# A change to a kernel

A Trainium2 kernel in raw Bass for eight cores. Each change is traced through the code before it is run; then its result is given, and at the end why.

## The inputs

From the reference program:

~~~python
kernel_name = 'mk_seq_preln_d1_jaxref_1024_888129'
def setup_inputs(seed: int = 0):
    np.random.seed(seed)
    _w = jnp.asarray
    def _L0_attn_setup():
        import jax, jax.numpy as jnp
        import numpy as np
        B, N, DIM = (2, 4096, 1024)
        H, DH, F = (16, 64, 256)
        key = jax.random.key(seed)
        ks = jax.random.split(key, 12)
        s = 1.0 / np.sqrt(DIM)
        inp = {'x': jax.random.normal(ks[0], (B, N, DIM), jnp.float32), 'Wq': jax.random.normal(ks[1], (DIM, H * DH), jnp.float32) * s, 'bq': jax.random.normal(ks[2], (H * DH,), jnp.float32) * 0.02, 'Wk': jax.random.normal(ks[3], (DIM, H * DH), jnp.float32) * s, 'bk': jax.random.normal(ks[4], (H * DH,), jnp.float32) * 0.02, 'Wv': jax.random.normal(ks[5], (DIM, H * DH), jnp.float32) * s, 'bv': jax.random.normal(ks[6], (H * DH,), jnp.float32) * 0.02, 'Wproj': jax.random.normal(ks[7], (H * DH, DIM), jnp.float32) * s, 'bproj': jax.random.normal(ks[8], (DIM,), jnp.float32) * 0.02, 'wq_feat': jax.random.normal(ks[9], (DH, F), jnp.float32) / np.sqrt(DH), 'wk_feat': jax.random.normal(ks[10], (DH, F), jnp.float32) / np.sqrt(DH)}
        return inp
    _L0_attn_in = _L0_attn_setup()
    def _L0_ffn_setup():
        import jax, jax.numpy as jnp
        import numpy as np
        D_MODEL = 1024
        D_FF = 4096
        NUM_EXPERTS = 8
        B, N = (16, 1024)
        key = jax.random.key(seed)
        ks = jax.random.split(key, 7)
        s_in = 1.0 / np.sqrt(D_MODEL)
        s_ff = 1.0 / np.sqrt(D_FF)
        return {'x': jax.random.normal(ks[0], (B, N, D_MODEL), dtype=jnp.float32), 'Wr': jax.random.uniform(ks[1], (D_MODEL, NUM_EXPERTS), jnp.float32, -s_in, s_in), 'br': jax.random.uniform(ks[2], (NUM_EXPERTS,), jnp.float32, -s_in, s_in), 'W1': jax.random.uniform(ks[3], (NUM_EXPERTS, D_MODEL, D_FF), jnp.float32, -s_in, s_in), 'b1': jax.random.uniform(ks[4], (NUM_EXPERTS, D_FF), jnp.float32, -s_in, s_in), 'W2': jax.random.uniform(ks[5], (NUM_EXPERTS, D_FF, D_MODEL), jnp.float32, -s_ff, s_ff), 'b2': jax.random.uniform(ks[6], (NUM_EXPERTS, D_MODEL), jnp.float32, -s_ff, s_ff)}
    _L0_ffn_in = _L0_ffn_setup()
    _d = {
        "L0_attn_x": _L0_attn_in["x"],
        "L0_attn_Wq": _L0_attn_in["Wq"],
        "L0_attn_bq": _L0_attn_in["bq"],
        "L0_attn_Wk": _L0_attn_in["Wk"],
        "L0_attn_bk": _L0_attn_in["bk"],
        "L0_attn_Wv": _L0_attn_in["Wv"],
        "L0_attn_bv": _L0_attn_in["bv"],
        "L0_attn_Wproj": _L0_attn_in["Wproj"],
        "L0_attn_bproj": _L0_attn_in["bproj"],
        "L0_attn_wq_feat": _L0_attn_in["wq_feat"],
        "L0_attn_wk_feat": _L0_attn_in["wk_feat"],
        "L0_ffn_Wr": _L0_ffn_in["Wr"],
        "L0_ffn_br": _L0_ffn_in["br"],
        "L0_ffn_W1": _L0_ffn_in["W1"],
        "L0_ffn_b1": _L0_ffn_in["b1"],
        "L0_ffn_W2": _L0_ffn_in["W2"],
        "L0_ffn_b2": _L0_ffn_in["b2"],
    }
    _x0 = _d["L0_attn_x"]
    _d["L0_attn_x"] = jax.random.normal(jax.random.fold_in(jax.random.key(seed), 1), (8, 8192, 1024), dtype=_x0.dtype)
    del _x0
    return _d
~~~

## The kernel

This version passes the check below. Parts that the changes do not touch are left out, as marked.

~~~python
import contextlib
import numpy as np
import ml_dtypes
import concourse.bass as bass
import concourse.mybir as mybir
from concourse.bass_utils import run_bass_kernel_spmd
F32 = mybir.dt.float32
BF16 = mybir.dt.bfloat16
I32 = mybir.dt.int32
AF = mybir.ActivationFunctionType
ALU = mybir.AluOpType
AXX = mybir.AxisListType.X
N_CORES = 8
SEQ = 8192
D = 1024
H = 16
FD = 256
DFF = 4096
NEXP = 8
TG = 512
NG = SEQ // TG
NSUB = SEQ // 128
NU = 8 * NG
TC = 256
NCT = SEQ // TC
LAG_Q = 7
LAG_N = 10
LAG_P = 18
RING = 11
NSLOT = NU + LAG_P + 4
KB = 1024
SMALL0 = 16512
MAIN0 = 20352
MAIN_END = MAIN0 + 204 * KB
# ... lines 35 to 41 left out
def build_program():
    nc = bass.Bass("TRN2", target_bir_lowering=False)
    x_d = nc.dram_tensor("x", [SEQ, D], F32, kind="ExternalInput")
    wq_d = nc.dram_tensor("wq", [D, D], F32, kind="ExternalInput")
    wk_d = nc.dram_tensor("wk", [D, D], F32, kind="ExternalInput")
    wv_d = nc.dram_tensor("wv", [D, D], F32, kind="ExternalInput")
    wp_d = nc.dram_tensor("wp", [D, D], F32, kind="ExternalInput")
    bc_d = nc.dram_tensor("bcols", [128, 16], F32, kind="ExternalInput")
    bvr_d = nc.dram_tensor("bvrep", [128, D], F32, kind="ExternalInput")
    bpr_d = nc.dram_tensor("bprep", [128, D], F32, kind="ExternalInput")
    wqf_d = nc.dram_tensor("wqf", [128, FD], F32, kind="ExternalInput")
    wkf_d = nc.dram_tensor("wkf", [128, FD], F32, kind="ExternalInput")
    wr_d = nc.dram_tensor("wr", [128, 512], F32, kind="ExternalInput")
    rc_d = nc.dram_tensor("rconst", [128, 24], F32, kind="ExternalInput")
    w1_d = nc.dram_tensor("w1", [NEXP * D, DFF], F32, kind="ExternalInput")
    b1_d = nc.dram_tensor("b1", [NEXP * 128, 32], F32, kind="ExternalInput")
    w2_d = nc.dram_tensor("w2", [NEXP * DFF, D], F32, kind="ExternalInput")
    b2_d = nc.dram_tensor("b2", [NEXP, D], F32, kind="ExternalInput")
    eye_d = nc.dram_tensor("eyebf", [128, 128], BF16, kind="ExternalInput")
    eyef_d = nc.dram_tensor("eyef", [128, 128], F32, kind="ExternalInput")
    out_d = nc.dram_tensor("out", [SEQ, D], F32, kind="ExternalOutput")
    x1_scr = nc.dram_tensor("x1scr", [SEQ, D], F32, kind="Internal")
    xn_scr = nc.dram_tensor("xnscr", [NG, 128, 8, TG], BF16, kind="Internal")
    y_scr = nc.dram_tensor("yscr", [SEQ, D], BF16, kind="Internal")
    ds_scr = nc.dram_tensor("dsscr", [NG, H, TG], F32, kind="Internal")
    di_scr = nc.dram_tensor("discr", [NG, H, TG], F32, kind="Internal")
    ctx = contextlib.ExitStack()
    def at(name, shape, dt, off):
        return nc.alloc_sbuf_tensor_at(name, shape, dt, offset=off)
    small_at = [SMALL0]
    def small(name, shape, dt):
        n = 4 * int(np.prod(shape[1:]))
        t = at(name, shape, dt, small_at[0])
        small_at[0] += (n + 31) // 32 * 32
        assert small_at[0] <= MAIN0
        return t
    def main(name, shape, dt, kb):
        return at(name, shape, dt, MAIN0 + int(kb * KB))
    def sem(name):
        return ctx.enter_context(nc.semaphore(name))
# ... lines 82 to 103 left out
    mvy = small("mvy", [128, 8], F32)
    lnvy = small("lnvy", [128, 4], F32)
    rstdy = small("rstdy", [128, 4], F32)
    wk = main("wk_s", [128, 8, D], BF16, 0)
    wv = main("wv_s", [128, 8, D], BF16, 16)
    wq = main("wq_s", [128, 8, D], BF16, 32)
    wp = main("wp_s", [128, 8, D], BF16, 48)
# ... lines 111 to 118 left out
    dinvb = main("dinvb", [128, 8, TG], F32, 0)
    attT = [main(f"attT{i}", [128, 8, TG], BF16, 16 + 8 * i) for i in range(2)]
    qT = main("qT", [128, 8, TG], BF16, 80)
    xb = [main(f"xb{i}", [128, D], F32, 88 + 4 * i) for i in range(8)]
    wr = main("wr_s", [128, 512], F32, 120)
    qp = [main(f"qp{i}", [128, 2048], BF16, 128.25 + 4 * i) for i in range(RING)]
# ... lines 125 to 127 left out
    wqf = main("wqf_s", [128, FD], BF16, b0 + 0.25)
    wkf = main("wkf_s", [128, FD], BF16, b0 + 0.75)
    ctxT = main("ctxT", [128, 32, 64], BF16, b0 + 1.25)
    ks = main("ks", [128, 32, 32], BF16, b0 + 5.25)
    bprep = main("bprep_s", [128, D], F32, b0 + 7.25)
    dsb = main("dsb", [128, TG], F32, b0 + 11.25)
    dre = main("dre", [64, 64], F32, b0 + 13.25)
    drr = main("drr", [64, 64], F32, b0 + 13.5)
# ... lines 136 to 143 left out
    PF = [ctx.enter_context(nc.psum_tensor(f"pf{i}", [128, 1024], F32)) for i in range(2)]
    PK = ctx.enter_context(nc.psum_tensor("pk", [128, 512], F32))
    PV = ctx.enter_context(nc.psum_tensor("pv", [128, 512], F32))
    PC = ctx.enter_context(nc.psum_tensor("pc", [128, 512], F32))
    PT = ctx.enter_context(nc.psum_tensor("pt", [128, 512], F32))
    PTb = [b.bitcast(BF16) for b in (PT[:, :], PC[:, :], PF[1][:, 0:512], PF[1][:, 512:1024])]
    PD = PF[1][:, 0:512]
    PR = [PC[:, :], PF[1][:, 512:1024]]
    P1 = [PF[0][:, 0:256], PF[0][:, 512:768], PF[1][:, 0:256], PF[1][:, 512:768]]
    P2 = [PK[:, :], PV[:, :], PC[:, :], PT[:, :]]
    s_eye = sem("s_eye")
# ... lines 155 to 174 left out
    s_kmm = sem("s_kmm")
    s_kev = sem("s_kev")
    s_vmm = sem("s_vmm")
    s_vev = sem("s_vev")
    s_kf = sem("s_kf")
    s_kexp = sem("s_kexp")
# ... lines 181 to 183 left out
    s_cfin = sem("s_cfin")
    s_xnl = [sem(f"s_xnl{i}") for i in range(2)]
    s_qmm = sem("s_qmm")
    s_qev = sem("s_qev")
    s_qf = sem("s_qf")
    s_qexp = sem("s_qexp")
    s_dmm = sem("s_dmm")
    s_dadd = sem("s_dadd")
    s_dst = sem("s_dst")
    s_dld = sem("s_dld")
    s_drc = sem("s_drc")
    s_dist = sem("s_dist")
    s_dbc = [sem(f"s_dbc{i}") for i in range(2)]
    s_n = sem("s_n")
    s_att = sem("s_att")
# ... lines 199 to 201 left out
    s_x1 = sem("s_x1")
    s_x1st = [sem(f"s_x1st{i}") for i in range(8)]
    s_vy = sem("s_vy")
    s_rstdy = sem("s_rstdy")
    s_yaff = sem("s_yaff")
    s_ysm = sem("s_ysm")
    s_wr = sem("s_wr")
    s_yst = [sem(f"s_yst{i}") for i in range(8)]
# ... lines 210 to 214 left out
    s_gw1 = [sem(f"s_gw1_{i}") for i in range(5)]
# ... lines 216 to 221 left out
    s_oc = sem("s_oc")
    s_ost = [sem(f"s_ost{i}") for i in range(3)]
    N_CONST = 3
    def sp_prog(sp):
        def load_xa(n):
            if n >= 8:
                sp.wait_ge(s_aff, n - 7)
            sp.dma_start(out=xa[n % 8][:, :], in_=x_d[n * 128:(n + 1) * 128, :]
                         ).then_inc(s_xa[n % 8], 16)
        def load_xn(g):
            sp.wait_ge(s_xst[g % 2], 16 * (NG // 2))
            if g < 2:
                sp.wait_ge(s_vmm, 8 * (NG - 1 + g))
            else:
                sp.wait_ge(s_qmm, 8 * (g - 1))
            sp.dma_start(out=xnT[g % 2][:, :, :], in_=xn_scr[g]).then_inc(s_xnl[g % 2], 16)
        sp.dma_start(out=eye[:, :], in_=eye_d[:, :]).then_inc(s_eye, 16)
        for n in range(4):
            load_xa(n)
        sp.dma_start(out=bcols[:, :], in_=bc_d[:, :]).then_inc(s_bc, 16)
        sp.wait_ge(s_wk[1], 16)
        sp.dma_start(out=bvrep[:, :], in_=bvr_d[:, :]).then_inc(s_bv, 16)
# ... lines 244 to 248 left out
        sp.dma_start(out=bprep[:, :], in_=bpr_d[:, :]).then_inc(s_const, 16)
        sp.dma_start(out=eyef[:, :], in_=eyef_d[:, :]).then_inc(s_const, 16)
        sp.dma_start(out=rc[:, :], in_=rc_d[:, :]).then_inc(s_const, 16)
# ... lines 252 to 268 left out
        load_xn(0)
        load_xn(1)
        for u in range(NSLOT + 1):
            if u % 4 == 1 and 0 <= (u - 5) // 4 < 2 * NG:
                hf = (u - 5) // 4
                g, r0 = hf // 2, 2 * (hf % 2)
                sp.wait_ge(s_dadd, hf + 1)
                for r in (r0, r0 + 1):
                    sp.dma_start(out=ds_scr[g, 4 * r:4 * r + 4, :], in_=dsb[r:128:32, :]
                                 ).then_inc(s_dst, 16)
                sp.wait_ge(s_dst, 32 * (hf + 1))
                sp.dma_start(out=dre[:, :], in_=ds_scr[g, 4 * r0:4 * r0 + 8, :]
                             .rearrange("h (a b) -> (h a) b", b=64)).then_inc(s_dld, 16)
            if u % 4 == 3 and 0 <= (u - 7) // 4 < 2 * NG:
                hf = (u - 7) // 4
                g, h0 = hf // 2, 8 * (hf % 2)
                sp.wait_ge(s_drc, hf + 1)
                sp.dma_start(out=di_scr[g, h0:h0 + 8, :].rearrange("h (a b) -> (h a) b", b=64),
                             in_=drr[:, :]).then_inc(s_dist, 16)
                sp.wait_ge(s_dist, 16 * (hf + 1))
                if hf == 0:
                    sp.wait_ge(s_kmm, NU)
                if hf >= 2:
                    sp.wait_ge(s_att, 4 * (hf - 1))
                for par in range(2):
                    sp.dma_start(out=dinvb[64 * par:64 * par + 64, h0 // 2:h0 // 2 + 4, :],
                                 in_=di_scr[g, h0 + par:h0 + 8:2, :].partition_broadcast(64)
                                 ).then_inc(s_dbc[hf % 2], 16)
            if u % 8 == 1 and 2 <= (u + 15) // 8 < NG:
                load_xn((u + 15) // 8)
            if u % 2 == 1 and 0 <= (u - 11) // 2 < NSUB:
                n = (u - 11) // 2
                if n < 8:
                    sp.wait_ge(s_cfin, 8)
                else:
                    sp.wait_ge(s_yaff, n - 7)
                    sp.wait_ge(s_x1st[n % 8], 16 * (n // 8))
                sp.dma_start(out=xb[n % 8][:, :], in_=x_d[n * 128:(n + 1) * 128, :]
                             ).then_inc(s_xb[n % 8], 16)
            if u % 2 == 0 and 0 <= (u - LAG_P - 2) // 2 < NSUB:
                n = (u - LAG_P - 2) // 2
                sp.wait_ge(s_x1, 2 * n + 2)
                sp.dma_start(out=x1_scr[n * 128:(n + 1) * 128, :], in_=xb[n % 8][:, :]
                             ).then_inc(s_x1st[n % 8], 16)
            w = u - LAG_P - 6
            if w >= 0 and w % 4 < 2 and w // 4 < NSUB // 2:
                n = 2 * (w // 4) + w % 4
                sp.wait_ge(s_yaff, n + 1)
                sp.dma_start(out=y_scr[n * 128:(n + 1) * 128, :], in_=y[n % 8][:, :]
                             ).then_inc(s_yst[n % 8], 16)
            if u == 3:
                sp.wait_ge(s_cfin, 8)
                sp.dma_start(out=wr[:, :], in_=wr_d[:, :]).then_inc(s_wr, 16)
            if u == NU + 4:
                sp.wait_ge(s_qmm, NU)
                sp.wait_ge(s_qf, 2 * NU)
                for t in range(3):
                    load_yt(sp, t)
                for n in range(3):
                    load_x1(sp, n)
        for t in range(NCT):
            if t + 3 < NCT:
                sp.wait_ge(s_f1, F1_DONE[t])
# ... lines 332 to 341 left out
    def load_yt(sp, t):
        for n in (2 * t, 2 * t + 1):
            sp.wait_ge(s_yst[n % 8], 16 * (n // 8 + 1))
        sp.dma_start_transpose(out=ytc[t % 3][:, :, :], in_=y_scr[t * TC:(t + 1) * TC, :]
                               ).then_inc(s_ytc[t % 3], 16)
    def load_x1(sp, n):
        sp.wait_ge(s_x1st[n % 8], 16 * (n // 8 + 1))
        sp.dma_start(out=x1c[n % 3][:, :], in_=x1_scr[n * 128:(n + 1) * 128, :]
                     ).then_inc(s_x1c[n % 3], 16)
    def act_prog(act):
        n_ln = [0]
        def rstd_of(s_var, n_var, var, ln, out, s_out):
            act.wait_ge(s_var, n_var)
            act.activation(ln, var, AF.Ln, bias=epscol[:, :], scale=1.0).then_inc(s_ln, 1)
            n_ln[0] += 1
            act.wait_ge(s_ln, n_ln[0])
            act.activation(out, ln, AF.Exp, bias=0.0, scale=-0.5).then_inc(s_out, 1)
        def rstd_0(s):
            rstd_of(s_va, s + 1, mv[0][:, 2 * s + 1:2 * s + 2], lnv[0][:, s:s + 1],
                    rstd[0][:, s:s + 1],
                    s_rstd)
        def rstd_a(g):
            rstd_of(s_va, 4 * (g + 1), mv[g % 2][:, 1:8:2], lnv[g % 2][:, 0:4],
                    rstd[g % 2][:, 0:4], s_rstd)
        def rstd_y(j):
            s = 2 * (j % 2)
            rstd_of(s_vy, 2 * (j + 1), mvy[:, 2 * s + 1:2 * s + 4:2], lnvy[:, s:s + 2],
                    rstdy[:, s:s + 2], s_rstdy)
        def t_ev(g, p):
            n, s, half = 8 * g + p, p // 2, p % 2
            act.wait_ge(s_tp, n + 1)
            act.activation(xnT[g][:, 4 * half:4 * half + 4, s * 128:(s + 1) * 128],
                           PTb[n % 4][:, 0:512].rearrange("p (c t) -> p c t", t=128),
                           AF.Copy).then_inc(s_tev, 1)
        def k_ev(g, p):
            act.wait_ge(s_kmm, 8 * g + p + 1)
            act.activation(kT[:, p, :], PK[:, :], AF.Identity, bias=bkc[:, p:p + 1], scale=1.0
                           ).then_inc(s_kev, 1)
        def k_exp(g, p):
            n = 8 * g + p
            for par in range(2):
                act.wait_ge(s_kf, 2 * n + par + 1)
                if par == 0 and n >= 2:
                    act.wait_ge(s_ctx, n - 1)
                act.activation(kp[p % 2][:, par, :], PF[par][:, :], AF.Exp).then_inc(s_kexp, 1)
        def q_ev(n):
            act.wait_ge(s_qmm, n + 1)
            act.activation(qT[:, n % 8, :], PK[:, :], AF.Identity,
                           bias=bqc[:, n % 8:n % 8 + 1], scale=1.0).then_inc(s_qev, 1)
        def q_exp(u, fc):
            act.wait_ge(s_qf, 2 * u + fc + 1)
            if fc == 0 and u >= RING:
                act.wait_ge(s_n, u - RING + 1)
            act.activation(qp[u % RING][:, fc * 1024:(fc + 1) * 1024], PF[0][:, :], AF.Exp
                           ).then_inc(s_qexp, 1)
        act.wait_ge(s_ms, 1)
        act.activation(warm[:, :], epscol[:, :], AF.Ln, bias=epscol[:, :], scale=1.0)
        for s in range(4):
# ... lines 400 to 408 left out
        for g in range(NG):
            for p in range(8):
# ... lines 411 to 415 left out
                elif p >= 1:
                    if p == 1:
                        act.wait_ge(s_const, 16 * N_CONST)
                    q_ev(p - 1)
                if p == 4 and g + 3 < NG:
                    rstd_a(g + 3)
        for u in range(NSLOT + 1):
            if u < NU:
                q_exp(u, 0)
            if u + LAG_Q < NU:
                q_ev(u + LAG_Q)
            if u < NU:
                q_exp(u, 1)
            w = u - LAG_P - 4
            if w >= 0 and w % 4 == 0 and w < NU:
                rstd_y(w // 4)
        act.wait_ge(s_gb1, 16)
        for n, (t, fc) in enumerate(F1_ORDER):
            act.wait_ge(s_f1, n + 1)
            act.activation(hb[t % 3][:, fc, :], P1[n % 4], AF.Relu, bias=b1selT[:, fc:fc + 1],
                           scale=1.0).then_inc(s_hev, 1)
    def dve_prog(dve):
        n_d = [0]
        def mark(ins):
            n_d[0] += 1
            ins.then_inc(s_d, 1)
            return n_d[0]
# ... lines 443 to 464 left out
        def c_acc(g, p):
            dst = ctxacc[:, p * 512:(p + 1) * 512]
            dve.wait_ge(s_ctx, 8 * g + p + 1)
            if g == 0:
                dve.tensor_copy(dst, PC[0:65, :]).then_inc(s_cev, 1)
            else:
                dve.wait_ge(s_cev, 8 * (g - 1) + p + 1)
                dve.tensor_tensor(dst, PC[0:65, :], dst, ALU.add).then_inc(s_cev, 1)
        def v_ev(g, p):
            s, half = p % 4, p // 4
            if g == 0 and p == 0:
                dve.wait_ge(s_bv, 16)
            dve.wait_ge(s_vmm, 8 * g + p + 1)
            dve.tensor_tensor(v[g % 2][:, s, half * 8:half * 8 + 8, 0:64],
                              PV[:, :].rearrange("p (a b) -> p a b", b=64),
                              bvrep[:, half * 512:half * 512 + 512]
                              .rearrange("p (a b) -> p a b", b=64), ALU.add).then_inc(s_vev, 1)
        def c_fin(p):
            pv = PT[:, 0:260].rearrange("p (a b) -> p a b", b=65)
            dve.wait_ge(s_ctf, p + 1)
            dve.tensor_copy(ctxT[:, 4 * p:4 * p + 4, :], pv[:, :, 0:64])
            dve.tensor_copy(ks[:, 4 * p:4 * p + 4, p // 2], pv[:, :, 64]).then_inc(s_cfin, 1)
        def att(n):
            g, p = n // 8, n % 8
            dve.wait_ge(s_n, n + 1)
            if p % 4 == 0:
                dve.wait_ge(s_dbc[p // 4], 32 * (g + 1))
                if p == 0 and g >= 2:
                    dve.wait_ge(s_pr, 8 * (g - 1))
            dve.tensor_tensor(attT[g % 2][:, p, :], PV[:, :], dinvb[:, p, :], ALU.mult
                              ).then_inc(s_att, 1)
        def d_add(hf):
            dve.wait_ge(s_dmm, 2 * hf + 2)
            if hf >= 1:
                dve.wait_ge(s_dst, 32 * hf)
            dve.tensor_scalar(dsb[:, :], PD, 1e-6, None, ALU.add).then_inc(s_dadd, 1)
        def d_rec(hf):
            dve.wait_ge(s_dld, 16 * (hf + 1))
            if hf >= 1:
                dve.wait_ge(s_dist, 16 * hf)
            dve.reciprocal(drr[:, :], dre[:, :]).then_inc(s_drc, 1)
        def x1_ev(w):
            n, half = w // 2, w % 2
            dve.wait_ge(s_pr, w + 1)
            if half == 0:
                dve.wait_ge(s_xbp, n + 1)
            dst = xb[n % 8][:, half * 512:half * 512 + 512]
            dve.tensor_tensor(dst, PR[w % 2], dst, ALU.add).then_inc(s_x1, 1)
        def stats_y(w):
            n, half = w // 2, w % 2
            s = n % 4
            b = 12 * s
            dve.wait_ge(s_x1, w + 1)
            c = mark(dve.bn_stats(bsty[:, b + 6 * half:b + 6 * half + 6],
                                  xb[n % 8][:, half * 512:half * 512 + 512]))
            if half == 1:
                dve.wait_ge(s_d, c)
                dve.bn_aggr(mvy[:, 2 * s:2 * s + 2],
                            bsty[:, b:b + 12].rearrange("p (a b) -> p a b", b=6)
                            ).then_inc(s_vy, 1)
        def apply_y(n):
            s = n % 4
            dve.wait_ge(s_rstdy, n // 2 + 1)
            if n >= 8:
                dve.wait_ge(s_ysm, (n - 8) // 2 + 1)
                dve.wait_ge(s_yst[n % 8], 16 * (n // 8))
            dve.tensor_scalar(y[n % 8][:, :], xb[n % 8][:, :], mvy[:, 2 * s:2 * s + 1],
                              rstdy[:, s:s + 1], ALU.subtract, ALU.mult).then_inc(s_yaff, 1)
        dve.memset(epscol[:, :], 1e-5).then_inc(s_ms, 1)
        for i in range(2):
            dve.memset(v[i][:, :, :, 64:65], 1.0).then_inc(s_ms, 1)
        dve.memset(ks[:, :, :], 0.0).then_inc(s_ms, 1)
        dve.memset(ones128[:, :], 1.0).then_inc(s_ms, 1)
        dve.memset(ones32[:, :], 1.0).then_inc(s_ms, 1)
# ... lines 539 to 570 left out
        for u in range(NSLOT + 1):
            if u == 0:
                c_acc(NG - 1, 7)
                c_fin(6)
            if u == 1:
                c_fin(7)
            if 0 <= u - LAG_P - 1 < NU:
                stats_y(u - LAG_P - 1)
            w = u - LAG_P - 5
            if w >= 0 and w % 4 < 2 and w // 4 < NSUB // 2:
                apply_y(2 * (w // 4) + w % 4)
            if u % 4 == 3 and 0 <= (u - 7) // 4 < 2 * NG:
                d_rec((u - 7) // 4)
            if 0 <= u - LAG_N < NU:
                att(u - LAG_N)
            if u % 4 == 0 and 0 <= (u - 4) // 4 < 2 * NG:
                d_add((u - 4) // 4)
            if 0 <= u - LAG_P < NU:
                x1_ev(u - LAG_P)
        dve.wait_ge(s_wr, 16)
        dve.wait_ge(s_ysm, NSUB // 2)
        c = mark(dve.scalar_tensor_tensor(dsb[:, :], PT[:, :], 1.0, wr[:, :], ALU.mult,
                                          ALU.mult, accum_out=part[:, :]))
# ... lines 594 to 618 left out
    def pe_prog(pe):
# ... lines 620 to 666 left out
        def k_ctx(g, p):
            n = 8 * g + p
            pe.wait_ge(s_kexp, 2 * n + 2)
            if p == 0:
                pe.wait_ge(s_vev, 8 * (g + 1))
            if n >= 1:
                pe.wait_ge(s_cev, n)
            for par in range(2):
                for s in range(4):
                    i_c = pe.matmul(PC[0:65, par * 256:(par + 1) * 256],
                                    v[g % 2][:, s, 2 * p + par, :],
                                    kp[p % 2][:, par, s * 256:(s + 1) * 256],
                                    start=(s == 0), stop=(s == 3))
            i_c.then_inc(s_ctx, 1)
        def ctx_t(p):
            pe.wait_ge(s_cev, 8 * (NG - 1) + p + 1)
            if p >= 1:
                pe.wait_ge(s_cfin, p)
            for i in range(4):
                c0 = p * 512 + i * 128
                i_t = pe.transpose(PT[:, i * 65:(i + 1) * 65], ctxacc[:, c0:c0 + 128],
                                   eyef[0:65, 0:65])
            i_t.then_inc(s_ctf, 1)
        def q_proj(n):
            g, p = n // 8, n % 8
            if p == 0:
                pe.wait_ge(s_xnl[g % 2], 16 * (g // 2 + 1))
            if n == 0:
                pe.wait_ge(s_wq, 16)
                pe.wait_ge(s_kev, NU)
            else:
                pe.wait_ge(s_qev, n)
            for dc in range(8):
                i_q = pe.matmul(PK[:, :], wq[:, dc, p * 128:(p + 1) * 128],
                                xnT[g % 2][:, dc, :], start=(dc == 0), stop=(dc == 7))
            i_q.then_inc(s_qmm, 1)
        def q_feat(u, fc):
            if fc == 0:
                pe.wait_ge(s_qev, u + 1)
            if u == 0 and fc == 0:
                pe.wait_ge(s_kexp, 2 * NU)
            else:
                pe.wait_ge(s_qexp, 2 * u + fc)
            for par in range(2):
                i_f = pe.matmul(PF[0][:, par * 512:(par + 1) * 512],
                                wqf[64 * par:64 * par + 64, fc * 128:(fc + 1) * 128],
                                qT[64 * par:64 * par + 64, u % 8, :], start=True, stop=True)
            i_f.then_inc(s_qf, 1)
        def num(n):
            p = n % 8
            if n == 0:
                pe.wait_ge(s_cfin, 8)
                pe.wait_ge(s_vev, NU)
            else:
                pe.wait_ge(s_att, n)
            pe.wait_ge(s_qexp, 2 * n + 2)
            for fc in range(2):
                for par in range(2):
                    c0 = fc * 1024 + par * 512
                    i_n = pe.matmul(PV[64 * par:64 * par + 64, :],
                                    ctxT[:, 4 * p + 2 * par + fc, :],
                                    qp[n % RING][:, c0:c0 + 512], start=(fc == 0),
                                    stop=(fc == 1))
            i_n.then_inc(s_n, 1)
        def den(i):
            hf, k = i // 2, i % 2
            if i < 4:
                pe.wait_ge(s_cfin, 2 * i + 2)
            if k == 0 and hf >= 1:
                pe.wait_ge(s_dadd, hf)
            pe.wait_ge(s_qexp, 2 * (2 * i + 2))
            for fc in range(2):
                for j in range(4):
                    pair, par = 2 * i + j // 2, j % 2
                    c0 = fc * 1024 + par * 512
                    i_d = pe.matmul(PD[32 * j:32 * j + 32, :],
                                    ks[:, 4 * (pair % 8) + 2 * par + fc, :],
                                    qp[pair % RING][:, c0:c0 + 512],
                                    start=(k == 0 and fc == 0), stop=(k == 1 and fc == 1))
            i_d.then_inc(s_dmm, 1)
        def proj(w):
            g, s, half = w // 8, (w % 8) // 2, w % 2
            if w % 8 == 0:
                pe.wait_ge(s_att, 8 * (g + 1))
            if w == 0:
                pe.wait_ge(s_wp, 16)
            if w >= 2:
                pe.wait_ge(s_x1, w - 1)
            for dc in range(8):
                i_p = pe.matmul(PR[w % 2], attT[g % 2][:, dc, s * 128:(s + 1) * 128],
                                wp[:, dc, half * 512:half * 512 + 512],
                                start=(dc == 0), stop=(dc == 7))
            i_p.then_inc(s_pr, 1)
        def y_sum(j):
            pe.wait_ge(s_yaff, 2 * j + 2)
            if j == 0:
                pe.wait_ge(s_ms, 6)
            for half in range(2):
                for k in range(2):
                    r0 = 32 * (half + 2 * k)
                    i_s = pe.matmul(PT[r0:r0 + 32, :], ones32[:, :],
                                    y[(2 * j + k) % 8][:, half * 512:half * 512 + 512],
                                    start=(j == 0), stop=(j == NSUB // 2 - 1))
            i_s.then_inc(s_ysm, 1)
# ... lines 771 to 797 left out
                    ctx_t(p - 2)
        pe.wait_ge(s_wqf, 16)
        for u in range(NSLOT):
            if u < NU:
                q_feat(u, 0)
            if u == 0:
                k_ctx(NG - 1, 7)
                ctx_t(6)
            if u == 1:
                ctx_t(7)
            if u + LAG_Q < NU:
                q_proj(u + LAG_Q)
            if u < NU:
                q_feat(u, 1)
            if 0 <= u - LAG_N < NU:
                num(u - LAG_N)
            if u % 2 == 0 and 2 <= u < NU + 2:
                den((u - 2) // 2)
            if 0 <= u - LAG_P < NU:
                proj(u - LAG_P)
            w = u - LAG_P - 7
            if w >= 0 and w % 4 == 0 and w // 4 < NSUB // 2:
                y_sum(w // 4)
# ... lines 821 to 839 left out
        for b, (c0, cw) in enumerate(W1_BLOCKS):
# ... lines 841 to 861 left out
    def pool_prog(pool):
# ... lines 863 to 880 left out
        for n in range(NSUB):
            pool.wait_ge(s_xb[n % 8], 16 * (n // 8 + 1))
            pool.tensor_tensor(xb[n % 8][:, :], xb[n % 8][:, :], bprep[:, :], ALU.add
                               ).then_inc(s_xbp, 1)
        pool.wait_ge(s_rdve, 2)
        pool.tensor_copy(eseli[:, :], esel[:, :]).then_inc(s_idx, 1)
        pool.wait_ge(s_idx, 1)
        e = pool.value_load(eseli[0:1, 0:1])
        pool.dma_start(out=b1selT[:, :],
                       in_=b1_d.rearrange("(e p) f -> p e f", p=128)[:, bass.ds(e, 1), :]
                       ).then_inc(s_gb1, 16)
        for i in range(8):
            pool.wait_ge(s_x1st[i], 16 * (NSUB // 8))
        w1_src = w1_d.rearrange("(k p) f -> p k f", p=128)
        w2_src = w2_d.rearrange("(k p) c -> p k c", p=128)
        for b, (c0, cw) in enumerate(W1_BLOCKS):
            pool.dma_start(out=w1[:, :, c0:c0 + cw],
                           in_=w1_src[:, bass.ds(e * 8, 8), c0:c0 + cw]
                           ).then_inc(s_gw1[b], 16)
        pool.dma_start(out=b2rep[:, :],
                       in_=b2_d[bass.ds(e, 1), :].partition_broadcast(128)
                       ).then_inc(s_gb2, 16)
        for i in range(8):
            pool.wait_ge(s_yst[i], 16 * (NSUB // 8))
        for q, (f0, f1e) in enumerate(W2_BLOCKS):
            dst = w2a[:, f0:f1e, :] if f1e <= 18 else w2b[:, f0 - 18:f1e - 18, :]
# ... lines 907 to 916 left out
_NC_CACHE = {}
def _get_nc():
    if "nc" not in _NC_CACHE:
        _NC_CACHE["nc"] = build_program()
    return _NC_CACHE["nc"]
# ... lines 922 to 926 left out
    def c(a):
        return np.ascontiguousarray(np.asarray(a, dtype=f32))
    def rows(a):
        return np.ascontiguousarray(np.broadcast_to(c(a).reshape(1, -1), (128, a.size)))
    x = c(L0_attn_x)
    wqf = np.ascontiguousarray(np.concatenate([c(L0_attn_wq_feat)] * 2, axis=0))
# ... lines 933 to 959 left out
    for core in range(N_CORES):
# ... lines 961 to 964 left out
def kernel(**inputs):
    nc = _get_nc()
    in_maps = _stage_inputs(**inputs)
    res = run_bass_kernel_spmd(nc, in_maps, core_ids=list(range(N_CORES)))
    out = np.stack([np.asarray(r["out"], dtype=np.float32) for r in res.results], axis=0)
    return out
~~~

## The check

Each version is built for the chip and then run in the instruction-level simulator with its race detector on. The run must end, and the outputs must be finite and agree with the reference within bounds. A version can fail by a data race, a semaphore race, a deadlock, NaN or inf, wrong values, a read of memory that it has not written, or a refusal by the build. The simulator fills memory that was never written with NaN and refuses most reads of bytes that still belong to an earlier tile. The race detector takes semaphore waits and drains, with what follows from them, as order. Queue order serves between TensorE's matmuls and transposes, except in the row-tile case below; on another engine it does not order a compute instruction's write after an earlier compute instruction's read, whatever the distance. It also counts as data races, when nothing orders them, two engines on one PSUM bank and 32-partition quadrant, reads included; two matmuls from different row tiles of one tiling mode into one bank and quadrant; and two Pool instructions in which different Q7 cores both read or both write the same 16 partitions, the cores being counted from each operand's start partition. A wait on an engine's compute instruction covers its earlier compute instructions. Most reads of SBUF or PSUM bytes last written under another tensor's name are refused, padding included.

## Change 1, to the kernel above

~~~diff
--- before.py
+++ after.py
@@ -27,7 +27,8 @@
 LAG_N = 10
 LAG_P = 18
 RING = 11
-NSLOT = NU + LAG_P + 4
+NSLOT = NU + LAG_P + 8
+Y_ACT = range(52, 63)
 KB = 1024
 SMALL0 = 16512
 MAIN0 = 20352
@@ -63,8 +64,7 @@
     x1_scr = nc.dram_tensor("x1scr", [SEQ, D], F32, kind="Internal")
     xn_scr = nc.dram_tensor("xnscr", [NG, 128, 8, TG], BF16, kind="Internal")
     y_scr = nc.dram_tensor("yscr", [SEQ, D], BF16, kind="Internal")
-    ds_scr = nc.dram_tensor("dsscr", [NG, H, TG], F32, kind="Internal")
-    di_scr = nc.dram_tensor("discr", [NG, H, TG], F32, kind="Internal")
+    di_scr = nc.dram_tensor("discr", [2 * NG, 64, 64], F32, kind="Internal")
     ctx = contextlib.ExitStack()
     def at(name, shape, dt, off):
         return nc.alloc_sbuf_tensor_at(name, shape, dt, offset=off)
@@ -104,6 +104,8 @@
     mvy = small("mvy", [128, 8], F32)
     lnvy = small("lnvy", [128, 4], F32)
     rstdy = small("rstdy", [128, 4], F32)
+    nmy = small("nmy", [128, 4], F32)
+    nmry = small("nmry", [128, 4], F32)
     wk = main("wk_s", [128, 8, D], BF16, 0)
     wv = main("wv_s", [128, 8, D], BF16, 16)
     wq = main("wq_s", [128, 8, D], BF16, 32)
@@ -147,8 +149,8 @@
     PC = ctx.enter_context(nc.psum_tensor("pc", [128, 512], F32))
     PT = ctx.enter_context(nc.psum_tensor("pt", [128, 512], F32))
     PTb = [b.bitcast(BF16) for b in (PT[:, :], PC[:, :], PF[1][:, 0:512], PF[1][:, 512:1024])]
-    PD = PF[1][:, 0:512]
-    PR = [PC[:, :], PF[1][:, 512:1024]]
+    PD = PC[:, :]
+    PX = [PV[:, :], PK[:, :]]
     P1 = [PF[0][:, 0:256], PF[0][:, 512:768], PF[1][:, 0:256], PF[1][:, 512:768]]
     P2 = [PK[:, :], PV[:, :], PC[:, :], PT[:, :]]
     s_eye = sem("s_eye")
@@ -189,8 +191,7 @@
     s_qexp = sem("s_qexp")
     s_dmm = sem("s_dmm")
     s_dadd = sem("s_dadd")
-    s_dst = sem("s_dst")
-    s_dld = sem("s_dld")
+    s_dre = sem("s_dre")
     s_drc = sem("s_drc")
     s_dist = sem("s_dist")
     s_dbc = [sem(f"s_dbc{i}") for i in range(2)]
@@ -203,7 +204,9 @@
     s_x1st = [sem(f"s_x1st{i}") for i in range(8)]
     s_vy = sem("s_vy")
     s_rstdy = sem("s_rstdy")
-    s_yaff = sem("s_yaff")
+    s_yd = sem("s_y_dve")
+    s_ya = sem("s_y_act")
+    s_nmr = sem("s_nmr")
     s_ysm = sem("s_ysm")
     s_wr = sem("s_wr")
     s_yst = [sem(f"s_yst{i}") for i in range(8)]
@@ -222,6 +225,13 @@
     s_oc = sem("s_oc")
     s_ost = [sem(f"s_ost{i}") for i in range(3)]
     N_CONST = 3
+    def wait_y(eng, n):
+        if n in Y_ACT:
+            eng.wait_ge(s_ya, n - Y_ACT[0] + 1)
+        elif n < Y_ACT[0]:
+            eng.wait_ge(s_yd, n + 1)
+        else:
+            eng.wait_ge(s_yd, n + 1 - len(Y_ACT))
     def sp_prog(sp):
         def load_xa(n):
             if n >= 8:
@@ -269,43 +279,18 @@
         load_xn(0)
         load_xn(1)
         for u in range(NSLOT + 1):
-            if u % 4 == 1 and 0 <= (u - 5) // 4 < 2 * NG:
-                hf = (u - 5) // 4
-                g, r0 = hf // 2, 2 * (hf % 2)
-                sp.wait_ge(s_dadd, hf + 1)
-                for r in (r0, r0 + 1):
-                    sp.dma_start(out=ds_scr[g, 4 * r:4 * r + 4, :], in_=dsb[r:128:32, :]
-                                 ).then_inc(s_dst, 16)
-                sp.wait_ge(s_dst, 32 * (hf + 1))
-                sp.dma_start(out=dre[:, :], in_=ds_scr[g, 4 * r0:4 * r0 + 8, :]
-                             .rearrange("h (a b) -> (h a) b", b=64)).then_inc(s_dld, 16)
-            if u % 4 == 3 and 0 <= (u - 7) // 4 < 2 * NG:
-                hf = (u - 7) // 4
-                g, h0 = hf // 2, 8 * (hf % 2)
-                sp.wait_ge(s_drc, hf + 1)
-                sp.dma_start(out=di_scr[g, h0:h0 + 8, :].rearrange("h (a b) -> (h a) b", b=64),
-                             in_=drr[:, :]).then_inc(s_dist, 16)
-                sp.wait_ge(s_dist, 16 * (hf + 1))
-                if hf == 0:
-                    sp.wait_ge(s_kmm, NU)
-                if hf >= 2:
-                    sp.wait_ge(s_att, 4 * (hf - 1))
-                for par in range(2):
-                    sp.dma_start(out=dinvb[64 * par:64 * par + 64, h0 // 2:h0 // 2 + 4, :],
-                                 in_=di_scr[g, h0 + par:h0 + 8:2, :].partition_broadcast(64)
-                                 ).then_inc(s_dbc[hf % 2], 16)
             if u % 8 == 1 and 2 <= (u + 15) // 8 < NG:
                 load_xn((u + 15) // 8)
-            if u % 2 == 1 and 0 <= (u - 11) // 2 < NSUB:
-                n = (u - 11) // 2
+            if u % 2 == 1 and 0 <= (u - LAG_P + 8) // 2 < NSUB:
+                n = (u - LAG_P + 8) // 2
                 if n < 8:
                     sp.wait_ge(s_cfin, 8)
                 else:
-                    sp.wait_ge(s_yaff, n - 7)
+                    wait_y(sp, n - 8)
                     sp.wait_ge(s_x1st[n % 8], 16 * (n // 8))
                 sp.dma_start(out=xb[n % 8][:, :], in_=x_d[n * 128:(n + 1) * 128, :]
                              ).then_inc(s_xb[n % 8], 16)
-            if u % 2 == 0 and 0 <= (u - LAG_P - 2) // 2 < NSUB:
+            if u % 2 == 1 and 0 <= (u - LAG_P - 2) // 2 < NSUB:
                 n = (u - LAG_P - 2) // 2
                 sp.wait_ge(s_x1, 2 * n + 2)
                 sp.dma_start(out=x1_scr[n * 128:(n + 1) * 128, :], in_=xb[n % 8][:, :]
@@ -313,19 +298,20 @@
             w = u - LAG_P - 6
             if w >= 0 and w % 4 < 2 and w // 4 < NSUB // 2:
                 n = 2 * (w // 4) + w % 4
-                sp.wait_ge(s_yaff, n + 1)
+                wait_y(sp, n)
                 sp.dma_start(out=y_scr[n * 128:(n + 1) * 128, :], in_=y[n % 8][:, :]
                              ).then_inc(s_yst[n % 8], 16)
             if u == 3:
                 sp.wait_ge(s_cfin, 8)
                 sp.dma_start(out=wr[:, :], in_=wr_d[:, :]).then_inc(s_wr, 16)
-            if u == NU + 4:
-                sp.wait_ge(s_qmm, NU)
-                sp.wait_ge(s_qf, 2 * NU)
-                for t in range(3):
-                    load_yt(sp, t)
-                for n in range(3):
-                    load_x1(sp, n)
+            if u in (NU + 9, NU + 11, NU + 13):
+                if u == NU + 9:
+                    sp.wait_ge(s_qmm, NU)
+                    sp.wait_ge(s_qf, 2 * NU)
+                load_yt(sp, (u - NU - 9) // 2)
+        sp.wait_ge(s_gw1[2], 16)
+        for n in range(3):
+            load_x1(sp, n)
         for t in range(NCT):
             if t + 3 < NCT:
                 sp.wait_ge(s_f1, F1_DONE[t])
@@ -367,6 +353,42 @@
             s = 2 * (j % 2)
             rstd_of(s_vy, 2 * (j + 1), mvy[:, 2 * s + 1:2 * s + 4:2], lnvy[:, s:s + 2],
                     rstdy[:, s:s + 2], s_rstdy)
+        def apply_y(n):
+            s = n % 4
+            c = 2 * (n - Y_ACT[0])
+            act.activation(nmy[:, s:s + 1], mvy[:, 2 * s:2 * s + 1], AF.Copy, bias=0.0,
+                           scale=-1.0).then_inc(s_nmr, 1)
+            act.wait_ge(s_rstdy, n // 2 + 1)
+            act.wait_ge(s_nmr, c + 1)
+            act.activation(nmry[:, s:s + 1], nmy[:, s:s + 1], AF.Identity, bias=0.0,
+                           scale=rstdy[:, s:s + 1]).then_inc(s_nmr, 1)
+            act.wait_ge(s_nmr, c + 2)
+            act.wait_ge(s_ysm, (n - 8) // 2 + 1)
+            act.wait_ge(s_yst[n % 8], 16 * (n // 8))
+            act.activation(y[n % 8][:, :], xb[n % 8][:, :], AF.Identity,
+                           bias=nmry[:, s:s + 1], scale=rstdy[:, s:s + 1]).then_inc(s_ya, 1)
+        def d_regroup(hf):
+            act.wait_ge(s_dadd, hf + 1)
+            if hf >= 1:
+                act.wait_ge(s_drc, hf)
+            act.dma_start(out=dre[:, :],
+                          in_=dsb[0:128:16, :].rearrange("h (a b) -> h a b", b=64)
+                          ).then_inc(s_dre, 16)
+        def d_store(hf):
+            act.wait_ge(s_drc, hf + 1)
+            act.dma_start(out=di_scr[hf], in_=drr[:, :]).then_inc(s_dist, 16)
+        def d_spread(hf):
+            h0 = 4 * (hf % 2)
+            act.wait_ge(s_dist, 16 * (hf + 1))
+            if hf == 0:
+                act.wait_ge(s_kmm, NU)
+            if hf >= 2:
+                act.wait_ge(s_att, 4 * (hf - 1))
+            for par in range(2):
+                act.dma_start(out=dinvb[64 * par:64 * par + 64, h0:h0 + 4, :],
+                              in_=di_scr[hf, 32 * par:32 * par + 32, :]
+                              .rearrange("(c a) b -> c (a b)", a=8).partition_broadcast(64)
+                              ).then_inc(s_dbc[hf % 2], 16)
         def t_ev(g, p):
             n, s, half = 8 * g + p, p // 2, p % 2
             act.wait_ge(s_tp, n + 1)
@@ -392,7 +414,7 @@
             act.wait_ge(s_qf, 2 * u + fc + 1)
             if fc == 0 and u >= RING:
                 act.wait_ge(s_n, u - RING + 1)
-            act.activation(qp[u % RING][:, fc * 1024:(fc + 1) * 1024], PF[0][:, :], AF.Exp
+            act.activation(qp[u % RING][:, fc * 1024:(fc + 1) * 1024], PF[fc][:, :], AF.Exp
                            ).then_inc(s_qexp, 1)
         act.wait_ge(s_ms, 1)
         act.activation(warm[:, :], epscol[:, :], AF.Ln, bias=epscol[:, :], scale=1.0)
@@ -420,15 +442,23 @@
                 if p == 4 and g + 3 < NG:
                     rstd_a(g + 3)
         for u in range(NSLOT + 1):
-            if u < NU:
-                q_exp(u, 0)
             if u + LAG_Q < NU:
                 q_ev(u + LAG_Q)
             if u < NU:
+                q_exp(u, 0)
                 q_exp(u, 1)
+            if u % 4 == 0 and 4 <= u <= NU:
+                d_regroup(u // 4 - 1)
+            if u % 4 == 1 and 5 <= u <= NU + 1:
+                d_store((u - 5) // 4)
+            if u % 4 == 2 and 6 <= u <= NU + 2:
+                d_spread((u - 6) // 4)
             w = u - LAG_P - 4
             if w >= 0 and w % 4 == 0 and w < NU:
                 rstd_y(w // 4)
+                for n in (w // 2, w // 2 + 1):
+                    if n in Y_ACT:
+                        apply_y(n)
         act.wait_ge(s_gb1, 16)
         for n, (t, fc) in enumerate(F1_ORDER):
             act.wait_ge(s_f1, n + 1)
@@ -483,7 +513,7 @@
             pv = PT[:, 0:260].rearrange("p (a b) -> p a b", b=65)
             dve.wait_ge(s_ctf, p + 1)
             dve.tensor_copy(ctxT[:, 4 * p:4 * p + 4, :], pv[:, :, 0:64])
-            dve.tensor_copy(ks[:, 4 * p:4 * p + 4, p // 2], pv[:, :, 64]).then_inc(s_cfin, 1)
+            dve.tensor_copy(ks[:, 4 * p:4 * p + 4, 16 * (p % 2)], pv[:, :, 64]).then_inc(s_cfin, 1)
         def att(n):
             g, p = n // 8, n % 8
             dve.wait_ge(s_n, n + 1)
@@ -491,15 +521,15 @@
                 dve.wait_ge(s_dbc[p // 4], 32 * (g + 1))
                 if p == 0 and g >= 2:
                     dve.wait_ge(s_pr, 8 * (g - 1))
-            dve.tensor_tensor(attT[g % 2][:, p, :], PV[:, :], dinvb[:, p, :], ALU.mult
+            dve.tensor_tensor(attT[g % 2][:, p, :], PX[(n + LAG_N) % 2], dinvb[:, p, :], ALU.mult
                               ).then_inc(s_att, 1)
         def d_add(hf):
-            dve.wait_ge(s_dmm, 2 * hf + 2)
+            dve.wait_ge(s_dmm, hf + 1)
             if hf >= 1:
-                dve.wait_ge(s_dst, 32 * hf)
+                dve.wait_ge(s_dre, 16 * hf)
             dve.tensor_scalar(dsb[:, :], PD, 1e-6, None, ALU.add).then_inc(s_dadd, 1)
         def d_rec(hf):
-            dve.wait_ge(s_dld, 16 * (hf + 1))
+            dve.wait_ge(s_dre, 16 * (hf + 1))
             if hf >= 1:
                 dve.wait_ge(s_dist, 16 * hf)
             dve.reciprocal(drr[:, :], dre[:, :]).then_inc(s_drc, 1)
@@ -509,7 +539,7 @@
             if half == 0:
                 dve.wait_ge(s_xbp, n + 1)
             dst = xb[n % 8][:, half * 512:half * 512 + 512]
-            dve.tensor_tensor(dst, PR[w % 2], dst, ALU.add).then_inc(s_x1, 1)
+            dve.tensor_tensor(dst, PX[(w + LAG_P + 1) % 2], dst, ALU.add).then_inc(s_x1, 1)
         def stats_y(w):
             n, half = w // 2, w % 2
             s = n % 4
@@ -529,7 +559,7 @@
                 dve.wait_ge(s_ysm, (n - 8) // 2 + 1)
                 dve.wait_ge(s_yst[n % 8], 16 * (n // 8))
             dve.tensor_scalar(y[n % 8][:, :], xb[n % 8][:, :], mvy[:, 2 * s:2 * s + 1],
-                              rstdy[:, s:s + 1], ALU.subtract, ALU.mult).then_inc(s_yaff, 1)
+                              rstdy[:, s:s + 1], ALU.subtract, ALU.mult).then_inc(s_yd, 1)
         dve.memset(epscol[:, :], 1e-5).then_inc(s_ms, 1)
         for i in range(2):
             dve.memset(v[i][:, :, :, 64:65], 1.0).then_inc(s_ms, 1)
@@ -574,19 +604,20 @@
                 c_fin(6)
             if u == 1:
                 c_fin(7)
-            if 0 <= u - LAG_P - 1 < NU:
-                stats_y(u - LAG_P - 1)
+            if u % 4 == 1 and 5 <= u <= NU + 1:
+                d_add((u - 5) // 4)
+            if u % 4 == 2 and 6 <= u <= NU + 2:
+                d_rec((u - 6) // 4)
+            if 0 <= u - LAG_N < NU:
+                att(u - LAG_N)
+            if 0 <= u - LAG_P < NU:
+                x1_ev(u - LAG_P)
+                stats_y(u - LAG_P)
             w = u - LAG_P - 5
             if w >= 0 and w % 4 < 2 and w // 4 < NSUB // 2:
-                apply_y(2 * (w // 4) + w % 4)
-            if u % 4 == 3 and 0 <= (u - 7) // 4 < 2 * NG:
-                d_rec((u - 7) // 4)
-            if 0 <= u - LAG_N < NU:
-                att(u - LAG_N)
-            if u % 4 == 0 and 0 <= (u - 4) // 4 < 2 * NG:
-                d_add((u - 4) // 4)
-            if 0 <= u - LAG_P < NU:
-                x1_ev(u - LAG_P)
+                n = 2 * (w // 4) + w % 4
+                if n not in Y_ACT:
+                    apply_y(n)
         dve.wait_ge(s_wr, 16)
         dve.wait_ge(s_ysm, NSUB // 2)
         c = mark(dve.scalar_tensor_tensor(dsb[:, :], PT[:, :], 1.0, wr[:, :], ALU.mult,
@@ -688,77 +719,91 @@
                                    eyef[0:65, 0:65])
             i_t.then_inc(s_ctf, 1)
         def q_proj(n):
-            g, p = n // 8, n % 8
+            g, p, u = n // 8, n % 8, n - LAG_Q
             if p == 0:
                 pe.wait_ge(s_xnl[g % 2], 16 * (g // 2 + 1))
             if n == 0:
                 pe.wait_ge(s_wq, 16)
                 pe.wait_ge(s_kev, NU)
+            elif u < 0:
+                pe.wait_ge(s_qev, n)
+            elif u == 0:
+                pe.wait_ge(s_vev, NU)
+            elif u < LAG_N:
+                pe.wait_ge(s_qev, n - 1)
             else:
-                pe.wait_ge(s_qev, n)
+                pe.wait_ge(s_att, u - LAG_N + 1)
             for dc in range(8):
-                i_q = pe.matmul(PK[:, :], wq[:, dc, p * 128:(p + 1) * 128],
+                i_q = pe.matmul(PX[u % 2] if u >= 0 else PK[:, :],
+                                wq[:, dc, p * 128:(p + 1) * 128],
                                 xnT[g % 2][:, dc, :], start=(dc == 0), stop=(dc == 7))
             i_q.then_inc(s_qmm, 1)
-        def q_feat(u, fc):
-            if fc == 0:
-                pe.wait_ge(s_qev, u + 1)
-            if u == 0 and fc == 0:
-                pe.wait_ge(s_kexp, 2 * NU)
-            else:
-                pe.wait_ge(s_qexp, 2 * u + fc)
-            for par in range(2):
-                i_f = pe.matmul(PF[0][:, par * 512:(par + 1) * 512],
-                                wqf[64 * par:64 * par + 64, fc * 128:(fc + 1) * 128],
-                                qT[64 * par:64 * par + 64, u % 8, :], start=True, stop=True)
-            i_f.then_inc(s_qf, 1)
+        def q_feat(u):
+            pe.wait_ge(s_qev, u + 1)
+            for fc in range(2):
+                if u >= 1:
+                    pe.wait_ge(s_qexp, 2 * u - 1 + fc)
+                elif fc == 0:
+                    pe.wait_ge(s_kexp, 2 * NU)
+                for par in range(2):
+                    i_f = pe.matmul(PF[fc][:, par * 512:(par + 1) * 512],
+                                    wqf[64 * par:64 * par + 64, fc * 128:(fc + 1) * 128],
+                                    qT[64 * par:64 * par + 64, u % 8, :], start=True, stop=True)
+                i_f.then_inc(s_qf, 1)
         def num(n):
-            p = n % 8
+            p, u = n % 8, n + LAG_N
             if n == 0:
                 pe.wait_ge(s_cfin, 8)
-                pe.wait_ge(s_vev, NU)
+            if u > LAG_P:
+                pe.wait_ge(s_x1, u - LAG_P)
             else:
-                pe.wait_ge(s_att, n)
+                pe.wait_ge(s_qev, u + LAG_Q - 1)
             pe.wait_ge(s_qexp, 2 * n + 2)
             for fc in range(2):
                 for par in range(2):
                     c0 = fc * 1024 + par * 512
-                    i_n = pe.matmul(PV[64 * par:64 * par + 64, :],
+                    i_n = pe.matmul(PX[u % 2][64 * par:64 * par + 64, :],
                                     ctxT[:, 4 * p + 2 * par + fc, :],
                                     qp[n % RING][:, c0:c0 + 512], start=(fc == 0),
                                     stop=(fc == 1))
             i_n.then_inc(s_n, 1)
-        def den(i):
-            hf, k = i // 2, i % 2
-            if i < 4:
-                pe.wait_ge(s_cfin, 2 * i + 2)
-            if k == 0 and hf >= 1:
+        def den(hf):
+            if hf == 0:
+                pe.wait_ge(s_cfin, 8)
+            else:
                 pe.wait_ge(s_dadd, hf)
-            pe.wait_ge(s_qexp, 2 * (2 * i + 2))
-            for fc in range(2):
-                for j in range(4):
-                    pair, par = 2 * i + j // 2, j % 2
-                    c0 = fc * 1024 + par * 512
-                    i_d = pe.matmul(PD[32 * j:32 * j + 32, :],
-                                    ks[:, 4 * (pair % 8) + 2 * par + fc, :],
-                                    qp[pair % RING][:, c0:c0 + 512],
-                                    start=(k == 0 and fc == 0), stop=(k == 1 and fc == 1))
+            pe.wait_ge(s_qexp, 8 * (hf + 1))
+            for k in range(2):
+                for fc in range(2):
+                    for j in range(4):
+                        pair, par = 4 * hf + 2 * (j % 2) + k, j // 2
+                        c0 = fc * 1024 + par * 512
+                        i_d = pe.matmul(PD[32 * j:32 * j + 32, :],
+                                        ks[:, 4 * (pair % 8) + 2 * par + fc, :],
+                                        qp[pair % RING][:, c0:c0 + 512],
+                                        start=(k == 0 and fc == 0),
+                                        stop=(k == 1 and fc == 1))
             i_d.then_inc(s_dmm, 1)
         def proj(w):
-            g, s, half = w // 8, (w % 8) // 2, w % 2
+            g, s, half, u = w // 8, (w % 8) // 2, w % 2, w + LAG_P
             if w % 8 == 0:
                 pe.wait_ge(s_att, 8 * (g + 1))
             if w == 0:
                 pe.wait_ge(s_wp, 16)
-            if w >= 2:
+            if u - 1 + LAG_Q < NU:
+                pe.wait_ge(s_qev, u + LAG_Q)
+            elif u - 1 - LAG_N < NU:
+                pe.wait_ge(s_att, u - LAG_N)
+            else:
                 pe.wait_ge(s_x1, w - 1)
             for dc in range(8):
-                i_p = pe.matmul(PR[w % 2], attT[g % 2][:, dc, s * 128:(s + 1) * 128],
+                i_p = pe.matmul(PX[(u + 1) % 2], attT[g % 2][:, dc, s * 128:(s + 1) * 128],
                                 wp[:, dc, half * 512:half * 512 + 512],
                                 start=(dc == 0), stop=(dc == 7))
             i_p.then_inc(s_pr, 1)
         def y_sum(j):
-            pe.wait_ge(s_yaff, 2 * j + 2)
+            wait_y(pe, 2 * j)
+            wait_y(pe, 2 * j + 1)
             if j == 0:
                 pe.wait_ge(s_ms, 6)
             for half in range(2):
@@ -798,23 +843,21 @@
                     ctx_t(p - 2)
         pe.wait_ge(s_wqf, 16)
         for u in range(NSLOT):
-            if u < NU:
-                q_feat(u, 0)
+            if 0 <= u - LAG_N < NU:
+                num(u - LAG_N)
+            if 0 <= u - LAG_P < NU:
+                proj(u - LAG_P)
+            if u + LAG_Q < NU:
+                q_proj(u + LAG_Q)
             if u == 0:
                 k_ctx(NG - 1, 7)
                 ctx_t(6)
             if u == 1:
                 ctx_t(7)
-            if u + LAG_Q < NU:
-                q_proj(u + LAG_Q)
             if u < NU:
-                q_feat(u, 1)
-            if 0 <= u - LAG_N < NU:
-                num(u - LAG_N)
-            if u % 2 == 0 and 2 <= u < NU + 2:
-                den((u - 2) // 2)
-            if 0 <= u - LAG_P < NU:
-                proj(u - LAG_P)
+                q_feat(u)
+            if u % 4 == 0 and 4 <= u <= NU:
+                den(u // 4 - 1)
             w = u - LAG_P - 7
             if w >= 0 and w % 4 == 0 and w // 4 < NSUB // 2:
                 y_sum(w // 4)
@@ -889,14 +932,14 @@
         pool.dma_start(out=b1selT[:, :],
                        in_=b1_d.rearrange("(e p) f -> p e f", p=128)[:, bass.ds(e, 1), :]
                        ).then_inc(s_gb1, 16)
-        for i in range(8):
-            pool.wait_ge(s_x1st[i], 16 * (NSUB // 8))
         w1_src = w1_d.rearrange("(k p) f -> p k f", p=128)
         w2_src = w2_d.rearrange("(k p) c -> p k c", p=128)
         for b, (c0, cw) in enumerate(W1_BLOCKS):
             pool.dma_start(out=w1[:, :, c0:c0 + cw],
                            in_=w1_src[:, bass.ds(e * 8, 8), c0:c0 + cw]
                            ).then_inc(s_gw1[b], 16)
+        for i in range(8):
+            pool.wait_ge(s_x1st[i], 16 * (NSUB // 8))
         pool.dma_start(out=b2rep[:, :],
                        in_=b2_d[bass.ds(e, 1), :].partition_broadcast(128)
                        ).then_inc(s_gb2, 16)
~~~

### Trace

1. The hunks, in order.
- Constants: NSLOT becomes 128+18+8 = 154; `Y_ACT` is 52..62.
- DRAM: `ds_scr` goes; `di_scr` becomes [32, 64, 64]. Two small tiles, `nmy` and `nmry`, are new.
- PSUM: `PD` moves to PC. `PR` is replaced by `PX = [PV, PK]`.
- Semaphores: `s_dst`/`s_dld` become `s_dre`; `s_yaff` splits into `s_yd`/`s_ya` with `wait_y`; `s_nmr` is new.
- SP: the denominator DMAs leave; the x1 store's slot and the waits of the `xb` load and y store change; `load_yt` and `load_x1` move.
- ACT: `apply_y`, `d_regroup`, `d_store` and `d_spread` are new. `q_exp` reads `PF[fc]`. The slot loop runs `q_ev` first.
- DVE: `ks` column is now 16*(p%2); `att` and `x1_ev` read PX; waits and slot order change.
- PE: `q_proj`, `num` and `proj` write PX; `q_feat` uses both PF tensors; `den` runs once per four pairs; slot order changes.
- Pool: the w1 loads go ahead of the `s_x1st` waits.

2. Denominator layout. `den(hf)` writes rows 32j..32j+31 with pair = 4hf+2(j%2)+k and par = j//2. `ks` puts even pairs in column 0 and odd pairs in column 16, so row 32j+16k holds (par, pair offset 2(j%2)+k). `dsb[0:128:16]` gives index 2j+k = 4*par + offset. That makes `dre` row 8*(4par+c)+a. `d_spread` reads rows 32par..32par+31 as (c a), which is c = pair offset into `dinvb[..., h0:h0+4]`. The layout agrees. The other columns of `ks` are zeroed by the memset.

3. Is PC free for `PD`? `den(0)` waits `s_cfin` >= 8, which follows every `c_acc` read of PC on DVE. `den(hf)` then waits `s_dadd` >= hf. Closed by those two lines.

4. `dsb`, `dre`, `drr`. `d_add(hf)` waits `s_dre` 16*hf, `d_regroup` waits `s_drc` hf, `d_rec` waits `s_dre` 16(hf+1) and `s_dist` 16*hf. Each reuse has a wait. The DMAs are issued from ACT, which the Trainium skill's DMA page lists as an HWDGE issuer for plain copies. The regroup's source is 8x8x64 against 64x64, equal in element count (4096); the passing `b1selT` load also differs in rank from its source, so nothing printed shows a refusal.

5. Does the ACT wait in `d_store` form a cycle? ACT in slot 5 waits for `d_rec(0)`, which DVE runs in its slot 6. DVE before that needs `s_dmm` 1 from PE slot 4 and nothing from ACT beyond `s_qexp` 8, given in slot 3. In a middle trip, hf=10: ACT slot 45 waits DVE slot 46; DVE slot 45 needs `proj(27)` from PE slot 45, which needs `s_qev` >= 52, that is `q_ev(51)` in ACT slot 44. No cycle is seen.

6. `q_feat` on both PF tensors. For fc=0 at u the wait is `s_qexp` 2u-1, the count after `q_exp(u-1, 0)`; for fc=1 it is 2u, after `q_exp(u-1, 1)`. `q_exp` reads `PF[fc]`, so each tensor has been read. At u=0 `s_kexp` 2*NU covers both. Closed.

7. PX as seen by `num` and `proj`. In slot u, `num` writes `PX[u%2]`, whose last user was `proj` in slot u-1; the wait `s_x1` >= u-18 covers it. For 10 <= u <= 18 the last user was `q_proj(u+5)`, and the wait is `s_qev` >= u+6. The `att` index (n+10)%2 and the `x1_ev` index (w+19)%2 match the writers. These two pairs agree.

8. PX as seen by `q_proj`. The writer's operand is `PX[u % 2] if u >= 0 else PK[:, :]`, with u = n-7.
- n=6: u=-1, bank PK.
- n=7: u=0, bank PV, after `s_vev` NU.
- n=8: u=1, bank PK, after `s_qev` >= 7.
- n=9: u=2, bank PV, after `s_qev` >= 8.
- n=127: u=120, bank PV.
Does the reader follow? `q_ev` is printed in full in the base, and no hunk changes it: `act.activation(qT[:, n % 8, :], PK[:, :], AF.Identity, ...)`. The diff's ACT hunks add code before `t_ev` and alter `q_exp`, but leave `q_ev` alone. So `q_ev(7)` reads PK while `q_proj(7)` wrote PV.

9. Is the misdirected read at least ordered? `q_ev(7)` waits `s_qmm` >= 8, then reads PK. The next PE write to PK is `q_proj(8)` in slot 1. Its waits are `s_xnl[1]` >= 16 and `s_qev` >= 7; the latter is reached by `q_ev(6)` and says nothing of `q_ev(7)`. Between the two projections PE runs `k_ctx(15, 7)` (waits `s_kexp`, `s_cev`), `ctx_t(6)` (waits `s_cev`, `s_cfin`) and `q_feat(0)` (waits `s_qev` >= 1 and `s_kexp` 256). ACT runs `q_ev(7)` in its slot 0, after every `k_exp`, so none of these cover it. `load_xn(1)` waits only on earlier `s_xst` and `s_vmm` counts. Hence the ACT read of PK and the PE write of PK have no order: same bank, same quadrants. The Trainium skill's PSUM page calls two engines on one bank and quadrant at once a collision.

10. Later trips. `q_ev(9)` again reads PK while `q_proj(10)` waits only `s_qev` >= 9, so it is unordered too. From slot 10 on, PK also takes `num` and `proj` outputs, and an odd-n `q_ev` reads whichever is there. For n=7 the read gives either the output of `q_proj(6)` or part of `q_proj(8)`, under pair 7's bias. The queries of half the pairs would be wrong but finite, feeding Exp and the normalisation.

11. The remaining places. On ACT, `nmy` and `nmry` reuse s at n+4: `apply_y(n+4)` waits `s_rstdy`, set by an ACT instruction after `apply_y(n)`, so its reads are covered. `wait_y` counts are right: n=63 gives 63+1-11 = 53 on `s_yd`. `load_yt` at slots 137, 139 and 141 needs early y stores, long done. The moved w1 loads overlie buffers whose lines are partly left out, so that order is not judged.

12. Weighing. The certain fault is the unchanged `q_ev` reading PK while `q_proj` alternates PV and PK. It yields wrong queries, and before any output exists it yields an unordered PE write against an ACT read on bank PK, first at `q_ev(7)` against `q_proj(8)`. With the race detector on, that data race should be met before the value comparison; wrong values come second.

Verdict before the run: it fails with a data race (chance of passing: 2 in 100).

### Result

The version failed with a data race.

~~~text
PsumBankConflict: PSUM bank conflict (core 0): Activation READ(pk) and the earlier PE WRITE(pk) both use PSUM bank 4, partitions 0-31, and nothing orders them: the earlier instruction is PE instruction #4261 and engine Activation is only synchronized with PE instructions through #4240.
Prior Instruction I-13908 :  PE Matmult out=[dt.float32@pk_set:[[512, 128], [1, 512]]] in=[dt.bfloat16@xnT1_77_set+2048:[[4096, 128], [1, 512]], dt.bfloat16@wq_s_74_set+4096:[[8192, 128], [1, 128]]] start_tensor_calc=False stop_tensor_calc=False tile_size=(128, 128) tile_position=(0, 0) 
Current Instruction I-2427 : ACT Activation out=[dt.bfloat16@qT_98_set+3584:[[4096, 128], [1, 512]]] in=[dt.float32@pk_set:[[512, 128], [1, 512]], dt.float32@bcols_s_57_set+15:[[16, 128], [1, 1]], 1, 0] func=ActivationFunctionType.Identity  update:S[s_qev]++1
~~~

## Trying a fix

Steps 8 and 9 found this. The Activation writing `qT`+3584 with `bcols`+15 is `q_ev(7)`; the PE write #4261 from `xnT1`+2048 and `wq`+4096 is `q_proj(8)`, `dc` 4. ACT is synchronized only through #4240. `q_ev` needs its writer's bank: PK below `LAG_Q`, then alternating `PX`.

~~~diff
--- before.py
+++ after.py
@@ -409,5 +409,6 @@
         def q_ev(n):
             act.wait_ge(s_qmm, n + 1)
-            act.activation(qT[:, n % 8, :], PK[:, :], AF.Identity,
+            act.activation(qT[:, n % 8, :],
+                           PX[(n - LAG_Q) % 2] if n >= LAG_Q else PK[:, :], AF.Identity,
                            bias=bqc[:, n % 8:n % 8 + 1], scale=1.0).then_inc(s_qev, 1)
         def q_exp(u, fc):
~~~

`q_ev(7)` now reads PV while `q_proj(8)` writes PK, and `q_proj(9)` returns to PV only after `s_qev` 8. From slot 10 the chain per bank is `num`, `att`, `q_proj`, `q_ev`, then `proj` and `x1_ev` from slot 18; each printed wait counts the preceding reader, tails included. No new wait is added, so no new cycle. The risk left is the earlier w1 loads and moved `load_yt`, whose buffer offsets are not printed. Chance of passing: 88 in 100.

The patched version passed the check.

The run confirms the bank choice in `q_ev` and, in the simulator, the earlier w1 loads and moved `load_yt` that the forecast left open; the patched version was not run on a chip. The patch cures the fault: each projection is read from the bank that `q_proj` wrote. It adds no wait and gives up no part of the change. The printed code shows no other place to mend.

## Why change 1 failed

The deciding rule, in the check and in the Trainium skill's PSUM page, is that two engines on one bank and quadrant must be ordered. Before the change, each `q_proj(n)` with n >= 1 wrote PK after `pe.wait_ge(s_qev, n)`, and `q_proj(0)` after `pe.wait_ge(s_kev, NU)`, so one bank with one wait was safe.

A chip would be harmed too: that page says overlap raises `PSUM_COLLISION`, and even without overlap the code reads the wrong projection.

The trace in hindsight. The forecast was right and by the real cause. Step 8 found the stale `PK[:, :]` in `q_ev`, and step 9 named the exact pair.

Step 5, "nothing from ACT beyond `s_qexp` 8": `d_rec(0)` also waits `s_dre` >= 16 from the `d_regroup(0)` DMA in ACT slot 4, and PE reaches `den(0)` only after `q_proj(11)`, which waits `s_qev` >= 10, given in ACT slot 2. All of these come before the wait in ACT slot 5, so there is still no cycle.

Step 10, "queries of half the pairs": the affected n are the odd ones from 7 to 127, which is 61 of 128. Its "From slot 10 on, PK also takes `num` and `proj` outputs" is early too: slot 10's `num(0)` writes PV, and PK first takes a `num` output in slot 11 and a `proj` output in slot 18.

Step 11, "waits `s_rstdy` ... so its reads are covered": in `apply_y` the `nmy` write comes before that wait. The earlier read of `nmy` is covered by `act.wait_ge(s_nmr, c + 2)`.

The wrong values of steps 10 and 12 were never seen on their own, since the race was reported first; the repair removes them too. The pass of the patched version settles, for the simulator, the doubts of steps 4, 5 and 11, the left-out w1 placement included.

To carry over. When a change makes a producer alternate between PSUM banks, check that every consumer, including one outside the diff, picks its bank by the same index. Then recheck that each relaxed reuse wait covers the last reader of that bank.
